# A change to a kernel

A Trainium2 kernel in raw Bass. Each change is traced through the code before it is run; then its result is given, and at the end why.

## The inputs

The reference program's inputs, by name, type and shape:

~~~text
x: float32 [16, 128, 256]
ctx_2048: float32 [16, 128, 256]
mask_BxS2_ff1: float32 [16, 128]
L0_attn_Wq: float32 [256, 256]
L0_attn_bq: float32 [256]
L0_attn_Bq: float32 [16, 256]
L0_attn_Aq: float32 [256, 16]
L0_attn_Wk: float32 [256, 256]
L0_attn_bk: float32 [256]
L0_attn_Bk: float32 [16, 256]
L0_attn_Ak: float32 [256, 16]
L0_attn_Wv: float32 [256, 256]
L0_attn_bv: float32 [256]
L0_attn_Bv: float32 [16, 256]
L0_attn_Av: float32 [256, 16]
L0_attn_Wo: float32 [256, 256]
L0_attn_bo: float32 [256]
L0_attn_Bo: float32 [16, 256]
L0_attn_Ao: float32 [256, 16]
L0_xattn_ssm_kernel: float32 [16, 256]
L0_xattn_D: float32 [16]
L0_ffn_W: float32 [256, 256]
L0_ffn_gate_w: float32 [8, 256]
L0_ffn_A: float32 [8, 16, 256]
L0_ffn_B: float32 [8, 256, 16]
L1_attn_W_K: float32 [16, 128, 256]
L1_attn_W_Q: float32 [16, 128, 256]
L1_attn_W_V: float32 [16, 128, 256]
L1_attn_W_O: float32 [256, 2048]
L1_xattn_Wq: float32 [256, 256]
L1_xattn_bq: float32 [256]
L1_xattn_Wk: float32 [256, 256]
L1_xattn_bk: float32 [256]
L1_xattn_Wv: float32 [256, 256]
L1_xattn_bv: float32 [256]
L1_xattn_Wqf: float32 [64, 16]
L1_xattn_Wkf: float32 [64, 16]
L1_xattn_Wo: float32 [256, 256]
L1_xattn_bo: float32 [256]
L1_ffn_sim_matrix: float32 [256, 32]
L1_ffn_gates: float32 [32]
L1_ffn_w_q: float32 [32, 64, 256]
L1_ffn_w_k: float32 [32, 64, 256]
L1_ffn_w_v: float32 [32, 64, 256]
L1_ffn_o_weights: float32 [32, 64, 256]
~~~

## The kernel

This version passes the check below. Parts that the changes do not touch are left out, as marked.

~~~python
from contextlib import ExitStack
import concourse.bass as bass
from concourse import mybir
F32 = mybir.dt.float32
F32R = mybir.dt.float32r
ALU = mybir.AluOpType
ACT = mybir.ActivationFunctionType
AX = mybir.AxisListType.X
P = 128
NB = 16
G = 4
NG = NB // G
D = 256
DC = D // P
# ... lines 15 to 18 left out
class Chain:
    def __init__(self, eng, sem, it, per):
        self.eng, self.sem, self.it, self.per, self.n = eng, sem, it, per, 0
    def done(self, ins):
        self.n += 1
        ins.then_inc(self.sem, 1)
        self.eng.wait_ge(self.sem, self.it * self.per + self.n)
# ... lines 26 to 31 left out
def pair(t, *index):
    return t[0][index], t[1][index]
class Program:
    def __init__(self, nc, io):
        self.nc, self.io = nc, io
        self.sems = []
    def sem(self, name):
        self.sems.append(self.nc.alloc_semaphore(name=name))
        return self.sems[-1]
# ... lines 41 to 44 left out
class Norm:
    def __init__(self, pr, ctx):
        nc = pr.nc
        self.nc, self.pr = nc, pr
        sb = lambda n, shape, dt: ctx.enter_context(nc.sbuf_tensor(f"norm_{n}", shape, dt))
# ... lines 50 to 54 left out
        sem = lambda n: nc.alloc_semaphore(name=f"norm_{n}")
# ... lines 56 to 71 left out
    def vector_stats(self, dve, it):
        nc, x = self.nc, self.pr.x
        g = it % NG if isinstance(it, int) else it
# ... lines 75 to 84 left out
    def vector_apply(self, dve, it):
        nc, x = self.nc, self.pr.x
        g = it % NG if isinstance(it, int) else it
        dve.wait_ge(self.s_pool, self.done(it))
        for j in range(G):
            last = nc.vector.tensor_scalar(self.xn[:, j, :], x[:, g * G + j, :], self.meanvar[:, j, 0:1],
                                           self.rstd[:, j:j + 1], ALU.subtract, ALU.mult)
# ... lines 92 to 101 left out
    def hi_chunk(self, act, it, c, bank, hi):
        act.wait_ge(self.s_tr, DC * (self.done(it) - 1) + c + 1)
        self.nc.scalar.copy(hi[:, c, :], bank[:, :]).then_inc(self.s_hi, 1)
    def lo_chunk(self, dve, it, c, bank, hi, lo):
        dve.wait_ge(self.s_hi, DC * (self.done(it) - 1) + c + 1)
        self.nc.vector.tensor_tensor(lo[:, c, :], bank[:, :], hi[:, c, :].bitcast(F32), ALU.subtract)\
# ... lines 108 to 112 left out
    def scalar_hi(self, act, it, out=None):
# ... lines 114 to 118 left out
def stage_lora_attention(pr):
    nc, io, x, banks = pr.nc, pr.io, pr.x, pr.banks
    H, HD, R = 16, 16, 16
# ... lines 122 to 126 left out
    with ExitStack() as ctx:
        sb = lambda n, shape, dt=F32: ctx.enter_context(nc.sbuf_tensor(f"la_{n}", shape, dt))
        sem = lambda n: pr.sem(f"la_{n}")
# ... lines 130 to 142 left out
        VW = 2 * HD
        at = 2 * GH * NPAIR
        v = pr.shared[:, at:at + 2 * G * H * VW].rearrange("p (i j h c) -> p i j h c", i=2, j=G, h=H)
# ... lines 146 to 149 left out
        at += 2 * G * H * VW
        prob, probT = [pr.shared[:, at + 4 * P * n:at + 4 * P * (n + m)].rearrange("p (i s k) -> p i s k", i=m, s=4)
# ... lines 152 to 169 left out
        block = ctx.enter_context(nc.Block())
# ... lines 171 to 177 left out
        def wait(eng, event, count):
            if count > 0:
                eng.wait_ge(event, count)
        def load_x(eng, t):
            eng.dma_start(x[:, t * G:(t + 1) * G, :],
# ... lines 183 to 198 left out
        def _(pool):
# ... lines 200 to 211 left out
            PIECES = [(d, half) for d in range(CONV_C) for half in range(2)]
            FIRST = N - U - len(PIECES)
# ... lines 214 to 223 left out
            for n in range(N - 1):
# ... lines 225 to 230 left out
                if FIRST <= n < FIRST + len(PIECES):
                    if n == FIRST:
                        pool.wait_ge(pr.conv_loaded, 16 * 4)
                    conv_piece(*PIECES[n - FIRST])
# ... lines 235 to 387 left out
        def _(act):
# ... lines 389 to 403 left out
            def keep_v(t, half, bank):
                act.wait_ge(v_ps, 2 * t + half + 1)
                wait(act, av_ps, U * (t - 1))
                src = bank[:, :].rearrange("p (j h e d) -> p j h e d", j=2, e=2, d=HD)
                own = v[:, t % 2, 2 * half:2 * half + 2].rearrange("p j (h e) c -> p j h e c", e=2)
                for e in range(2):
                    last = nc.scalar.copy(own[:, :, :, e, e * HD:(e + 1) * HD], src[:, :, :, e])
# ... lines 411 to 419 left out
            def keep_o(b):
                act.wait_ge(av_ps, RG * (b + 1))
                wait(act, o_ps, b - 1)
                nc.scalar.copy(oT[0][:, b % 2, :, :], b_v[:, 0:D].rearrange("p (c t) -> p c t", c=DC))\
# ... lines 424 to 444 left out
            for m, n in enumerate((0, 1, 2, 3)):
                act.wait_ge(w_f32, ORDER.index(n) + 1)
                nc.scalar.copy(w[0][:, n], w_raw[:, n]).then_inc(w_hi, 1)
# ... lines 448 to 471 left out
        def _(dve):
# ... lines 473 to 484 left out
            def o_rest(b):
                dve.wait_ge(ot_hi, b + 1)
                nc.vector.tensor_tensor(oT[1][:, b % 2, :, :], b_v[:, 0:D].rearrange("p (c t) -> p c t", c=DC),
                                        oT[0][:, b % 2, :, :].bitcast(F32), ALU.subtract).then_inc(ot_lo, 1)
# ... lines 489 to 512 left out
            for m, n in enumerate(ORDER):
# ... lines 514 to 519 left out
            for n in range(4):
# ... lines 521 to 524 left out
                nc.vector.tensor_tensor(w[1][:, n], w_raw[:, n], w[0][:, n].bitcast(F32), ALU.subtract)\
# ... lines 526 to 555 left out
CONV_H, CONV_C = 16, 8
NPAIR = CONV_C * (CONV_C + 1) // 2
OFF = [d * CONV_C - d * (d - 1) // 2 for d in range(CONV_C)]
GH = G * CONV_H
def conv_input(pr, i):
    return pr.kt[:, :, bass.ds(i * GH, GH), :]
def conv_products(pr, eng, i, distances=range(1, CONV_C)):
    own = conv_input(pr, i)
    for d in distances:
        last = eng.tensor_tensor(pr.kk[:, :, :, OFF[d]:OFF[d] + CONV_C - d], own[:, :, :, 0:CONV_C - d],
                                 own[:, :, :, d:CONV_C], ALU.mult)
    return last
def conv_squares(pr, eng, i):
    own = conv_input(pr, i)
    return eng.tensor_tensor(pr.kk[:, :, :, 0:CONV_C], own, own, ALU.mult)
# ... lines 571 to 574 left out
def stage_long_conv(pr):
    nc, io, x, banks = pr.nc, pr.io, pr.x, pr.banks
    H, C = CONV_H, CONV_C
# ... lines 578 to 584 left out
    with ExitStack() as ctx:
        sb = lambda n, shape, dt=F32: ctx.enter_context(nc.sbuf_tensor(f"lc_{n}", shape, dt))
        sem = lambda n: pr.sem(f"lc_{n}")
# ... lines 588 to 597 left out
        block = ctx.enter_context(nc.Block())
# ... lines 599 to 604 left out
        def schedule(eng, body):
            body(0, True, False)
            with eng.Fori(1, NG - 1) as it:
# ... lines 608 to 610 left out
        def _(pool):
            pool.wait_ge(pr.le_hi, 2)
            nc.gpsimd.tensor_tensor(pr.le_w[1], pr.le_w32[:], pr.le_w[0].bitcast(F32), ALU.subtract)
            nc.gpsimd.tensor_tensor(pr.le_u[1][:], pr.le_u32[:], pr.le_u[0][:].bitcast(F32), ALU.subtract)
# ... lines 615 to 619 left out
            with pool.Fori(2, NG) as it:
# ... lines 621 to 623 left out
        def _(pe):
            def conv(i, first=False):
                if not first:
                    pe.wait_ge(kk_ok, 2 * i)
                    pe.wait_ge(sq_ok, i)
                for g, heads in enumerate(GROUPS):
                    lo_bank, hi_bank = b_c[2 * (g % 2)], b_c[2 * (g % 2) + 1]
                    pe.wait_ge(c_ok, BASE + i * NGR + g - 1)
                    for n, h in enumerate(heads):
# ... lines 633 to 640 left out
            def sum_slots(i):
                for s in range(C):
                    pe.wait_ge(yq_ok, i * C + s + 1)
                    for j in range(G):
                        for half in range(HALF):
                            first = (half * G + j) * H
                            last = nc.tensor.matmul(
                                b_x[j // 2][:, (j % 2) * D + half * P:(j % 2) * D + half * P + P],
                                yq[:, s, first:first + H, :], pr.ident[:], is_transpose=True,
# ... lines 650 to 652 left out
            def group(i, first, last):
                if not last:
                    conv(i + 1)
                if not first:
                    pe.wait_ge(x_ok, i * G)
                if last:
                    pe.wait_ge(norm.s_hi, DC * norm.done(i))
                    norm.tensor_transpose(pe, NG)
                sum_slots(i)
                if not last:
                    norm.tensor_transpose(pe, i + 1)
            conv(0, first=True)
            norm.tensor_transpose(pe, 0)
            schedule(pe, group)
        @block.scalar
        def _(act):
            def squares(i):
                nc.scalar.activation(kk[:, :, :, 0:C], conv_input(pr, i), ACT.Square).then_inc(sq_ok, 1)
            def keep_conv(i):
                buf = y[:, i % 2, :].rearrange("p (a bh n) -> p a bh n", a=HALF, n=NPAIR)
                for g, heads in enumerate(GROUPS):
                    act.wait_ge(c_ps, i * NGR + g + 1)
                    for half in range(HALF):
                        src = b_c[2 * (g % 2) + half][:, 0:len(heads) * N]
                        dst = buf[:, half].rearrange("p (b h) n -> p h b n", h=H)[:, heads[0]:heads[-1] + 1]
                        ins = nc.scalar.copy(dst, src.rearrange("p (h b n) -> p h b n", b=G, n=NPAIR))
                    ins.then_inc(c_ok, 1)
            def group(i, first, more):
                if not first:
                    act.wait_ge(yq_ok, i * C)
                keep_conv(i + 1)
                if more:
                    squares(i + 2)
                act.wait_ge(yq_ok, (i + 1) * C)
                norm.scalar_hi(act, i + 1, xT)
            act.sem_inc(c_ok, BASE)
            act.wait_ge(pr.le_loaded, 16 * 3)
            nc.scalar.copy(pr.le_w[0], pr.le_w32[:]).then_inc(pr.le_hi, 1)
            nc.scalar.copy(pr.le_u[0][:], pr.le_u32[:]).then_inc(pr.le_hi, 1)
# ... lines 692 to 694 left out
            group(0, True, True)
            with act.Fori(1, NG - 2) as it:
                group(it, False, True)
            group(NG - 2, False, False)
            norm.scalar_hi(act, NG)
        @block.vector
        def _(dve):
# ... lines 702 to 706 left out
            def group(i, first, last):
                if not last:
                    dve.wait_ge(c_ps, (i + 1) * NGR)
                    conv_products(pr, nc.vector, i + 1, range(1, VECTOR_D[0 if first else 1]))\
                        .then_inc(kk_ok, 1)
                if not first:
                    add_sums(i - 1)
                if last:
                    dve.wait_ge(x_ok, G)
                norm.vector_stats(dve, NG if last else i + 1)
                dve.wait_ge(norm.s_hi, DC * norm.done(i))
                norm.vector_apply(dve, NG if last else i + 1)
                dve.wait_ge(c_ok, BASE + (i + 1) * NGR)
                yv = y[:, i % 2, :].rearrange("p (bh n) -> p bh n", n=NPAIR)
                qv = xT[:].rearrange("p a (bh c) -> p (a bh) c", c=C)
                for s in range(C):
                    if not first:
                        dve.wait_ge(slot_ps, (i - 1) * C + s + 1)
                    ins = nc.vector.tensor_tensor(yq[:, s, :, s:C], yv[:, :, OFF[s]:OFF[s] + C - s],
                                                  qv[:, :, 0:C - s], ALU.mult)
                    if s > 0:
                        d = C - s
                        ins = nc.vector.tensor_tensor(yq[:, s, :, 0:s], yv[:, :, OFF[d]:OFF[d] + s],
                                                      qv[:, :, d:C], ALU.mult)
                    ins.then_inc(yq_ok, 1)
                if last:
# ... lines 733 to 738 stand in the diff
    W = D + E * R + E
    b_p, b_o, b_h = banks[0:2], banks[2:6], banks[6:8]
    w, up = pr.le_w, pr.le_u
    with ExitStack() as ctx:
        sb = lambda n, shape, dt=F32: ctx.enter_context(nc.sbuf_tensor(f"le_{n}", shape, dt))
        sem = lambda n: pr.sem(f"le_{n}")
        norm = pr.norm
        norm.enter_stage(2, 1, b_p)
        h = pr.h_or_w[:].rearrange("p (b n) -> p b n", b=NB)
        logit = sb("logit", [P, NB, E])
        stat = sb("stat", [P, 4, NB])
        prob = sb("prob", [P, NB, E])
        left = sb("left", [P, NB, E])
        is_best = sb("is_best", [P, NB, E])
        order = pr.le_order[:].unsqueeze(1).to_broadcast([P, NB, E])
# ... lines 754 to 792 stand in the diff
                pe.wait_ge(norm.s_lo, DC * norm.split(it))
                for j in range(G):
                    pe.wait_ge(main_ok, it * G + j + 1)
                    for c in range(DC):
                        last = product(nc, b_o[j][:, 0:W], pair(norm.xT, slice(None), c, slice(j * P, j * P + P)),
                                       pair(w, slice(None), c), c == 0, c == DC - 1)
                    last.then_inc(p_ps, 1)
            products(0)
            with pe.Fori(1, NG) as it:
# ... lines 802 to 811 left out
            for it in range(NG):
                if it + 1 < NG:
                    turn(it + 1)
                if it == T_TURN:
                    norm.tensor_transpose(pe, NG)
                pe.wait_ge(h_lo, it + 1)
                for j in range(G):
                    pe.wait_ge(x_ok, it * G + j + 1)
                    product(nc, b_o[j][:, 0:D], pair(hT, slice(None), it % 2, slice(j * P, j * P + P)),
# ... lines 821 to 841 stand in the diff
                act.wait_ge(h_ps, it + 1)
# ... lines 843 to 850 stand in the diff
                for j in range(G):
                    dve.wait_ge(h_ok, it * G + j + 1)
                    nc.vector.tensor_tensor(x[:, it * G + j, :], b_o[j][:, 0:D], x[:, it * G + j, :], ALU.add)
                    nc.vector.tensor_copy(logit[:, bass.ds(it * G + j, 1), :],
                                          b_o[j][:, D + E * R:W].unsqueeze(1)).then_inc(main_ok, 1)
            dve.sem_inc(main_ok, G)
            dve.sem_inc(x_ok, G)
            with dve.Fori(0, NG - 1) as it:
# ... lines 859 to 862 left out
            dve.wait_ge(main_ok, G + NB)
# ... lines 864 to 866 left out
            nc.vector.tensor_tensor(logit[:], logit[:], per_e(stat[:, 0, :]), ALU.subtract).then_inc(d_ok, 1)
# ... lines 868 to 891 left out
            def low(it):
                dve.wait_ge(h_hi, it + 1)
                nc.vector.tensor_tensor(hT[1][:, it % 2], b_h[it % 2][:, :], hT[0][:, it % 2].bitcast(F32),
                                        ALU.subtract).then_inc(h_lo, 1)
# ... lines 896 to 898 left out
            low(0)
            for it in range(NG):
# ... lines 901 to 903 left out
                if it + 1 < NG:
                    low(it + 1)
                if it == T_TURN:
                    norm.vector_lo(dve, NG)
                for j in range(G):
                    dve.wait_ge(o_ps, it * G + j + 1)
                    nc.vector.tensor_tensor(x[:, it * G + j, :], b_o[j][:, 0:D], x[:, it * G + j, :],
                                            ALU.add).then_inc(x_ok, 1)
                if it == 0:
                    dve.wait_ge(x_ok, G + G)
                    norm.vector_stats(dve, NG)
# ... lines 915 to 921 stand in the diff
    VH = 4
    SCALE = HD ** -0.5
    b_p, b_s, b_t, b_z, b_o = banks[0:2], banks[2:4], banks[4], banks[5], banks[6:8]
    with ExitStack() as ctx:
        sb = lambda n, shape, dt=F32: ctx.enter_context(nc.sbuf_tensor(f"wa_{n}", shape, dt))
        sem = lambda n: pr.sem(f"wa_{n}")
        norm = pr.norm
        norm.enter_stage(3, 2, b_p)
        xT = norm.xT
        wq, wk, wv = [tuple(t[:].rearrange("p (c n) -> p c n", c=DC) for t in pr.wide[n]) for n in range(3)]
        wo = tuple(t[:].rearrange("p (h n) -> p h n", h=H) for t in pr.wide[3])
# ... lines 933 to 939 stand in the diff
        prob = sb("prob", [P, 2, G, P])
        probT = sb("probT", [P, 2, G, P])
        z = [t[:].rearrange("p (n t) -> p n t", n=2) for t in pr.le_w_or_z]
        loaded = sem("masks_loaded")
        q_ps, q_ok, k_ps, k_ok = sem("q_in_psum"), sem("q_ready"), sem("k_in_psum"), sem("k_ready")
        v_ps, v_ok = sem("v_in_psum"), sem("v_ready")
        s_ps, masked_ok = sem("scores_in_psum"), sem("scores_masked")
        max_ok, exp_ok = sem("negmax_ready"), sem("exps_ready")
        r_ok, prob_ok = sem("rsum_ready"), sem("probs_ready")
        t_ps, t_ok = sem("probsT_in_psum"), sem("probsT_ready")
# ... lines 950 to 956 stand in the diff
        def in_range(h, last):
            return h < H or not last
        def v_units(t, last):
            units = V_UNITS.get(t, []) if t < H - 2 or not last else []
            return units[:1], units[1:]
# ... lines 962 to 967 stand in the diff
            def normalise(n, s):
                pool.wait_ge(r_ok, BASE + n + 1)
                nc.gpsimd.tensor_tensor(prob[:, s], prob[:, s], rsum[:, s, :].unsqueeze(2).to_broadcast([P, G, P]),
                                        ALU.mult).then_inc(prob_ok, 1)
            def group(it, last):
                for t in range(H):
                    if in_range(t + 1, last):
                        normalise(it * H + t + 1, (t + 1) % 2)
                    if t == T_STATS:
# ... lines 977 to 983 stand in the diff
        def _(pe):
            def scores(n, s):
                pe.wait_ge(q_ok, BASE + n + 1)
                pe.wait_ge(k_ok, BASE + n + 1)
                pe.wait_ge(masked_ok, BASE + n - 1)
                for j in range(G):
                    t = slice(j * P, (j + 1) * P)
                    last = nc.tensor.matmul(b_s[s][:, t], q[:, s, t], k[:, s, t], start=True, stop=True)
                last.then_inc(s_ps, 1)
            def project_q(n, h, v_before):
                cols = slice(h * HD, (h + 1) * HD)
                pe.wait_ge(q_ok, BASE + n)
                pe.wait_ge(v_ok, BASE + v_before)
                for c in range(DC):
                    last = product(nc, b_p[0][:, :], pair(wq, slice(None), c, cols), pair(xT, slice(None), c),
                                   c == 0, c == DC - 1)
                last.then_inc(q_ps, 1)
            def project_k(n, h):
                cols = slice(h * HD, (h + 1) * HD)
                pe.wait_ge(k_ok, BASE + n)
                for c in range(DC):
# ... lines 1005 to 1011 stand in the diff
                g, j = divmod(unit, G)
                pe.wait_ge(q_ok, BASE + q_before)
                pe.wait_ge(v_ok, BASE + n)
                for c in range(DC):
                    last = product(nc, b_p[0][:, :], pair(xT, slice(None), c, slice(j * P, (j + 1) * P)),
                                   pair(wv, slice(None), c, slice(g * VH * HD, (g + 1) * VH * HD)),
# ... lines 1018 to 1025 left out
            def weigh(it, h):
                n = it * H + h
                g, m = divmod(h, VH)
                pe.wait_ge(t_ok, BASE + n + 1)
                pe.wait_ge(v_ok, BASE + it * H + G * (g + 1))
                pe.wait_ge(z_lo, BASE + n)
                for j in range(G):
                    last = nc.tensor.matmul(b_z[:, j * P:(j + 1) * P], v[:, g % 2, j, m * HD:(m + 1) * HD],
                                            probT[:, h % 2, j, :], start=True, stop=True)
# ... lines 1035 to 1040 stand in the diff
                    last = product(nc, b_o[j // 2][:, (j % 2) * D:(j % 2) * D + D],
                                   pair(z, slice(None), h % 2, slice(j * P, (j + 1) * P)),
                                   pair(wo, slice(None), h), h == 0 and j % 2 == 0, h == H - 1)
                last.then_inc(o_ps, 1)
            def group(it, last):
                n_v = G
                for t in range(H):
                    n = it * H + t
                    early, late = v_units(t, last)
                    turning = t == H - 2 and not last
# ... lines 1051 to 1057 stand in the diff
                    if t >= 1 and not (early and t < H - 2):
# ... lines 1059 to 1066 stand in the diff
                        pe.wait_ge(q_ok, BASE + it * H + H)
                        pe.wait_ge(v_ok, BASE + it * H + H)
                        pe.wait_ge(k_ok, BASE + it * H + H)
                        norm.tensor_transpose(pe, it + 1)
                    weigh(it, t)
                    for unit in late:
                        values(it * H + n_v, unit % H, it * H + H + 1)
                        n_v += 1
                    if t == H - 1:
                        if not last:
                            project_k(n + 2, 1)
                            project_q(n + 2, 1, it * H + n_v)
                        project(it, t)
# ... lines 1080 to 1086 stand in the diff
            scores(0, 0)
# ... lines 1088 to 1094 stand in the diff
        def _(act):
            def exps(n, s):
                act.wait_ge(max_ok, BASE + n + 1)
                for j in range(G):
                    last = nc.scalar.activation(prob[:, s, j, :], prob[:, s, j, :], ACT.Exp,
                                                bias=negmax[:, s, j:j + 1], scale=SCALE,
                                                accum_out=sums[:, s, j:j + 1])
                last.then_inc(exp_ok, 1)
            def keep_q(n, s):
# ... lines 1104 to 1112 stand in the diff
            def group(it, last):
                for t in range(H):
                    n = it * H + t
                    early, late = v_units(t, last)
                    if in_range(t + 2, last) and t < H - 2:
                        keep_q(n + 2, t % 2)
                    if in_range(t + 1, last):
                        exps(n + 1, (t + 1) % 2)
                    if t == H - 2 and not last:
                        keep_q(n + 2, t % 2)
                    for unit in early:
                        keep_v(it, unit)
                    if t == T_TURN:
                        norm.scalar_hi(act, it + 1)
                    act.wait_ge(z_ps, BASE + n + 1)
                    act.wait_ge(o_ps, BASE + n - 1)
                    nc.scalar.copy(z[0][:, t % 2, :], b_z[:, :]).then_inc(z_hi, 1)
                    for unit in late:
# ... lines 1131 to 1146 stand in the diff
        def _(dve):
            def row_max(n, s, chain):
                dve.wait_ge(s_ps, BASE + n + 1)
                dve.wait_ge(t_ps, BASE + n - 1)
                nc.vector.tensor_tensor(prob[:, s], b_s[s][:, :].rearrange("p (j k) -> p j k", j=G),
                                        causal[:].unsqueeze(1).to_broadcast([P, G, P]), ALU.add)\
                    .then_inc(masked_ok, 1)
# ... lines 1154 to 1165 left out
            def group(it, last):
                chain = Chain(dve, chain_s, it, H)
                chain.n = 1
                for t in range(H):
                    n = it * H + t
                    if in_range(t + 1, last):
                        row_max(n + 1, (t + 1) % 2, chain)
                    if in_range(t + 2, last) and t < H - 1:
                        keep_k(n + 2, t % 2)
                    dve.wait_ge(t_ps, BASE + n + 1)
                    dve.wait_ge(z_ps, BASE + n - 1)
                    nc.vector.tensor_copy(probT[:, t % 2], b_t[:, :].rearrange("p (j k) -> p j k", j=G))\
# ... lines 1178 to 1183 stand in the diff
                        norm.vector_stats(dve, it + 1)
                    if t == T_APPLY:
                        norm.vector_apply(dve, it + 1)
                    if t == T_TURN:
                        norm.vector_lo(dve, it + 1)
                    dve.wait_ge(z_hi, n + 1)
                    nc.vector.tensor_tensor(z[1][:, t % 2, :], b_z[:, :], z[0][:, t % 2, :].bitcast(F32),
                                            ALU.subtract).then_inc(z_lo, 1)
                    if t == H - 1 and not last:
                        keep_k(n + 2, t % 2)
                dve.wait_ge(o_ps, BASE + it * H + H)
                for j in range(G):
                    nc.vector.tensor_tensor(x[:, it * G + j, :], b_o[j // 2][:, (j % 2) * D:(j % 2) * D + D],
                                            x[:, it * G + j, :], ALU.add).then_inc(x_ok, 1)
                if not last:
                    chain.n -= 1
                chain.close()
# ... lines 1201 to 1213 stand in the diff
    nc = pr.nc
    W = D + P + 8
    with ExitStack() as ctx:
        sb = lambda c, n, shape, dt=F32: c.enter_context(nc.sbuf_tensor(n, shape, dt))
        pr.le_w_or_z = (sb(ctx, "le_w_or_z_hi", [P, 2 * GT], F32R), sb(ctx, "le_w_or_z_lo", [P, 2 * GT], F32R))
        pr.le_w = [t[:, 0:DC * W].rearrange("p (c n) -> p c n", c=DC) for t in pr.le_w_or_z]
        pr.le_u = (sb(ctx, "le_u_hi", [P, D], F32R), sb(ctx, "le_u_lo", [P, D], F32R))
        pr.le_order = sb(ctx, "le_order", [P, 8])
        with ExitStack() as conv:
# ... lines 1223 to 1226 left out
            pr.shared = sb(conv, "v_or_conv", [P, 6 * GH * NPAIR])
            pr.kk = pr.shared[:, 0:2 * GH * NPAIR].rearrange("p (a bh n) -> p a bh n", a=2, n=NPAIR)
            stage_lora_attention(pr)
            pr.release_semaphores()
            pr.le_w32 = sb(conv, "le_w32", [P, DC, W])
            pr.le_u32 = sb(conv, "le_u32", [P, D])
            stage_long_conv(pr)
# ... lines 1234 to 1239 stand in the diff
def linear_attention(pr, ctx, mix):
    nc, io, x, banks = pr.nc, pr.io, pr.x, pr.banks
    H, HD, F = 16, 16, 64
    RG = 4
    T = H // 2
    VW = 2 * HD
    b_p, b_v, b_f, b_kv, b_nd = banks[0], banks[1], pr.psum[:, 2:2 + RG, :], banks[6], banks[7]
    sb = lambda n, shape, dt=F32: ctx.enter_context(nc.sbuf_tensor(f"li_{n}", shape, dt))
    both = lambda n, shape: (sb(f"{n}_hi", shape, F32R), sb(f"{n}_lo", shape, F32R))
    sem = lambda n: pr.sem(f"li_{n}")
    norm = pr.norm
    norm.enter_stage(4, 3, [b_p] * 2)
    w32 = pr.h_or_w[:].rearrange("p (w c n) -> p w c n", w=4, c=DC)
# ... lines 1253 to 1266 left out
    kv = sb("kv", [P, 2, T, 2, 2, HD])
# ... lines 1268 to 1289 left out
    def wait(eng, event, count):
        if count > 0:
            eng.wait_ge(event, count)
# ... lines 1293 to 1324 left out
    def tensor_program(pe):
# ... lines 1326 to 1373 left out
        def numerators_and_denominators(n):
# ... lines 1375 to 1378 left out
            for part in range(2):
                for m in range(DC):
                    for r in range(RG):
                        at = (part * DC + m) * P
                        last = nc.tensor.matmul(b_nd[32 * r:32 * r + 32, at:at + P],
# ... lines 1384 to 1397 left out
        def early(n):
# ... lines 1399 to 1412 left out
            for part, at in MIX_AT.items():
                if n == at:
                    pe.wait_ge(mix.kept if part else qT_ok, DC * part if part else DC * NG)
                    turn_x(NG + part, 0)
        def late(n):
# ... lines 1418 to 1433 left out
            for part, at in MIX_AT.items():
                if n == at:
# ... lines 1436 to 1481 left out
    def scalar_program(act):
        def keep_kt(t):
# ... lines 1484 to 1486 left out
            nc.scalar.copy(kt[0][:, t % 2].rearrange("p c (b t) -> p c b t", b=G), kt32[:, :, t * G:(t + 1) * G])\
# ... lines 1488 to 1500 left out
        def keep_key_values(n):
            act.wait_ge(kv_ps, n + 1)
            src = b_kv.rearrange("p (t e k d) -> p t e k d", t=T, e=2, k=2)
            for e in range(2):
                rows = slice(F * e, F * e + F)
                ins = nc.scalar.copy(kv[rows, n % 2, :, :, e, :], src[rows, :, e])
# ... lines 1507 to 1511 left out
        def keep_o(n):
            act.wait_ge(o_ok, n + 1)
            wait(act, o_ps, n - 1)
            nc.scalar.copy(oT[0][:, n % 2], o[:]).then_inc(ot_hi, 1)
        act.wait_ge(pr.w_loaded, 16)
        for n in (Q, K, V, O):
            nc.scalar.copy(w[0][:, n], w32[:, n]).then_inc(w_hi, 1)
# ... lines 1519 to 1529 left out
        for n in range(NB):
# ... lines 1531 to 1541 left out
            for part, at in MIX_AT.items():
                if n == at:
# ... lines 1544 to 1555 left out
            for part, at in MIX_AT.items():
                if n == at:
# ... lines 1558 to 1560 left out
    def vector_program(dve):
        def kt_rest(t):
            dve.wait_ge(kt_hi, t + 1)
            nc.vector.tensor_tensor(kt[1][:, t % 2].rearrange("p c (b t) -> p c b t", b=G),
                                    kt32[:, :, t * G:(t + 1) * G],
                                    kt[0][:, t % 2].bitcast(F32).rearrange("p c (b t) -> p c b t", b=G),
                                    ALU.subtract).then_inc(kt_lo, 1)
        def keep_values(n):
            dve.wait_ge(v_ps, n + 1)
            wait(dve, kv_ps, n - 1)
            nc.vector.tensor_tensor(va[:, n % 2, :, 0:HD], b_v[:, 0:D].rearrange("p (h d) -> p h d", h=H),
# ... lines 1572 to 1584 left out
        def o_rest(n):
            dve.wait_ge(ot_hi, n + 1)
            nc.vector.tensor_tensor(oT[1][:, n % 2], o[:], oT[0][:, n % 2].bitcast(F32), ALU.subtract)\
# ... lines 1588 to 1593 left out
        for i, n in enumerate((Q, K, V, O)):
            dve.wait_ge(w_hi, i + 1)
            nc.vector.tensor_tensor(w[1][:, n], w32[:, n], w[0][:, n].bitcast(F32), ALU.subtract).then_inc(w_lo, 1)
# ... lines 1597 to 1662 left out
class ExpertMix:
    E, H, K = 32, 64, 16
    RG = P // E
    LOW = -3e38
    def __init__(self, pr, ctx):
        nc = pr.nc
        self.nc, self.pr = nc, pr
        E, H, RG = self.E, self.H, self.RG
        sb = lambda n, shape, dt=F32: ctx.enter_context(nc.sbuf_tensor(f"em_{n}", shape, dt))
        sem = lambda n: pr.sem(f"em_{n}")
# ... lines 1673 to 1721 left out
        io = self.pr.io
# ... lines 1723 to 1762 left out
    def vector_tail_var(self, dve, first, last, n):
        dve.wait_ge(self.s_stats, last)
        for j in range(first, last):
# ... lines 1766 to 1768 left out
        self.nc.vector.tensor_scalar(self.rstd[:, first:last], self.meanvar[:, first:last, 1], EPS, None, ALU.add)\
            .then_inc(self.s_var, 1)
    def vector_tail_apply(self, dve, first, last, n):
        dve.wait_ge(self.s_rstd, n)
        for j in range(first, last):
            ins = self.nc.vector.tensor_scalar(self.xn[:, j, :], self.pr.x[:, NB - G + j, :],
                                               self.meanvar[:, j, 0:1], self.rstd[:, j:j + 1],
                                               ALU.subtract, ALU.mult)
# ... lines 1777 to 1796 left out
    def tensor_program(self, pe):
        nc, pr, banks = self.nc, self.pr, self.pr.banks
        E, H = self.E, self.H
# ... lines 1800 to 1834 left out
        for n in range(4):
            c, half = divmod(n, 2)
            for m in range(8):
                at = (8 * half + m) * D + c * P
                last = self.mix(banks[n], m, self.w[:, 0, at:at + P])
            last.then_inc(self.v_ps, 1)
        for n in range(4):
            for m in range(8):
                at = (8 * n + m) * P
                last = self.mix(banks[4 + n], m, self.w[:, 1, at:at + P])
# ... lines 1845 to 1879 left out
    def scalar_program(self, act):
        nc, banks = self.nc, self.pr.banks
        act.wait_ge(self.simT_ps, 1)
        nc.scalar.copy(self.sim[:], banks[6][:, 0:DC * self.E].rearrange("p (c e) -> p c e", c=DC))\
# ... lines 1884 to 1886 left out
        nc.scalar.copy(self.xT[:, :, NB - G:NB - 1, :], early.rearrange("p c (b t) -> p c b t", b=3))\
            .then_inc(self.kept, 1)
        act.wait_ge(self.rep_tail, 2)
        nc.scalar.copy(self.xT[:, :, NB - 1, :], late).then_inc(self.kept, 1)
        act.wait_ge(self.exp_in, 1)
        nc.scalar.activation(self.weight[:], self.gated[:], ACT.Exp, bias=self.small[:, 0:1]).then_inc(self.exp_ok, 1)
        for n in (0, 2):
            act.wait_ge(self.v_ps, n + 1)
            for out, own in self.v_banks(n):
                last = nc.scalar.copy(out, own)
            last.then_inc(self.v_ok[0], 1)
        for n in (0, 2):
            act.wait_ge(self.o_ps, n + 1)
            nc.scalar.copy(*self.o_bank(n)).then_inc(self.o_ok[0], 1)
        for n in (0, 2):
            act.wait_ge(self.h_ps, n + 1)
            nc.scalar.copy(*self.h_bank(n)).then_inc(self.h_ok[0], 1)
    def vector_program(self, dve):
# ... lines 1905 to 1922 left out
        chain.done(nc.vector.scalar_tensor_tensor(logit[:], banks[4][0:NB, 0:E], self.repn[:, 0:1], self.sig[:],
                                                  ALU.mult, ALU.subtract))
# ... lines 1925 to 1967 left out
def stage_linear_attention_and_expert_mix(pr):
    nc = pr.nc
    with ExitStack() as ctx:
        mix = ExpertMix(pr, ctx)
        li_sync, li_gpsimd, li_tensor, li_scalar, li_vector = linear_attention(pr, ctx, mix)
        block = ctx.enter_context(nc.Block())
# ... lines 1974 to 1994 left out
    nc, io = pr.nc, pr.io
# ... lines 1996 to 2001 left out
def build(nc, io, stages):
    pr = Program(nc, io)
    with ExitStack() as ctx:
        pr.x = ctx.enter_context(nc.sbuf_tensor("x", [P, NB, D], F32))
        pr.ident = ctx.enter_context(nc.sbuf_tensor("ident", [P, P], F32))
        pr.wait_slot = ctx.enter_context(nc.sbuf_tensor("wait_slot", [1, 1], F32))
        pr.minus_half = ctx.enter_context(nc.sbuf_tensor("minus_half", [P, G], F32))
        pr.psum = ctx.enter_context(nc.psum_tensor("bank", [P, 8, 512], F32))
        pr.banks = [pr.psum[:, n, :] for n in range(8)]
        pr.norm = Norm(pr, ctx)
        pr.h_or_w = ctx.enter_context(nc.sbuf_tensor("h_or_w", [P, 2 * DC * D + 2 * 512], F32))
        pr.x_loaded = [pr.sem(f"x_loaded{t}") for t in range(NG)]
        pr.const_ok = pr.sem("consts_ready")
        pr.conv_loaded = nc.alloc_semaphore(name="conv_consts_loaded")
# ... lines 2016 to 2021 stand in the diff
                pr.release_semaphores()
        if stages < len(STAGES):
            store_output(pr)
STAGES = [first_layer_and_wide_attention, stage_linear_attention_and_expert_mix]
def kernel(**inputs):
    import numpy as np
    import concourse.bacc as bacc
# ... lines 2029 to 2044 left out
    r["l0_qk_bias"] = np.stack([a[f"L0_attn_b{n}"][rows].reshape(DC, P).T for n in "qk"], axis=1)
# ... lines 2046 to 2056 left out
    wide = [chunks(a[f"L1_attn_W_{n}"].reshape(-1, D).T).reshape(P, -1) for n in "QKV"]
    wide.append(a["L1_attn_W_O"].T.reshape(16, P, D).transpose(1, 0, 2).reshape(P, -1))
    r["wide_w"] = np.stack(wide)
# ... lines 2060 to 2064 left out
    for n, name in enumerate("qk"):
# ... lines 2066 to 2068 left out
    r["li_bqk"] = np.stack([a[f"L1_xattn_b{n}"].reshape(DC, P).T for n in "qk"], axis=1)
# ... lines 2070 to 2079 left out
    arrays, io = {}, {}
# ... lines 2081 to 2083 left out
        io[name] = nc.dram_tensor(f"in_{name}", v.shape, mybir.dt.from_np(v.dtype), kind="ExternalInput").ap()
# ... lines 2085 to 2088 left out
~~~

## The check

Each version is built for the chip and then run in the instruction-level simulator with its race detector on. The run must end, and the outputs must be finite and agree with the reference within bounds. A version can fail by a data race, a semaphore race, a deadlock, NaN or inf, wrong values, a read of memory that it has not written, or a refusal by the build. The simulator fills memory that was never written with NaN and refuses most reads of bytes that still belong to an earlier tile.

## Change 1, to the kernel above

~~~diff
--- before.py
+++ after.py
@@ -733,6 +733,15 @@
                     norm.vector_lo(dve, NG)
                     add_sums(i)
             schedule(dve, group)
+def wide_part(t, n, b):
+    if n == 3:
+        return t.rearrange("p (b c n) -> p b c n", b=4, c=DC)[:, b]
+    return t.rearrange("p (c n) -> p c n", c=DC)[:, :, b * WIDE_CHUNK:(b + 1) * WIDE_CHUNK]
+def split_high(pr, n, b, raw):
+    return pr.nc.scalar.copy(wide_part(pr.wide[n][0][:], n, b), raw)
+def split_low(pr, eng, n, b, raw):
+    return eng.tensor_tensor(wide_part(pr.wide[n][1][:], n, b), raw,
+                             wide_part(pr.wide[n][0][:], n, b).bitcast(F32), ALU.subtract)
 def stage_lora_experts(pr):
     nc, io, x, banks = pr.nc, pr.io, pr.x, pr.banks
     E, R, TOP, ALPHA = 8, 16, 2, 16.0
@@ -754,39 +763,31 @@
         rank = sb("rank", [P, NB, E])
         hw = sb("hw", [P, G, E * R])
         hT = (sb("hT_hi", [P, 2, G * P], F32R), sb("hT_lo", [P, 2, G * P], F32R))
-        RING = 4
-        raw = [sb(f"raw{n}", [P, WIDE_CHUNK]) for n in range(RING)]
+        PIECES = [(n, 0) for n in range(3)]
+        raw = [pr.wide_v[:, 0, 0:2, :], pr.wide_v[:, 0, 2:4, :], sb("raw", [P, DC, WIDE_CHUNK])[:]]
         p_ps, main_ok, h_ok = sem("proj_in_psum"), sem("main_added"), sem("h_kept")
         d_ok, e_ok, hw_ok = sem("logits_ready"), sem("exps_ready"), sem("hw_ready")
         h_ps, h_hi, h_lo = sem("hT_in_psum"), sem("hT_hi_ready"), sem("hT_ready")
         o_ps, x_ok = sem("out_in_psum"), sem("x_updated")
         chain_s = sem("vector_chain")
-        wide_in = [sem(f"wide_loaded{n}") for n in range(RING)]
+        wide_in = [sem(f"wide_loaded{n}") for n in range(len(PIECES))]
         wide_hi, wide_lo = sem("wide_hi"), sem("wide_ready")
         block = ctx.enter_context(nc.Block())
         T_TURN = NG - 1
-        PIECES = (0, 3, 6, 9, 11)
-        pieces = [(n, at) for n in range(4) for at in range(0, WIDE_COLS, WIDE_CHUNK)]
         @block.sync
         def _(sp):
-            for n, (m, at) in enumerate(pieces):
-                if n >= RING:
-                    sp.wait_ge(wide_lo, n - RING + 1)
-                sp.dma_start(raw[n % RING][:], io["wide_w"][m, :, at:at + WIDE_CHUNK]).then_inc(wide_in[n % RING], 16)
+            for i, (n, b) in enumerate(PIECES):
+                sp.dma_start(raw[i], wide_part(io["wide_w"][n], n, b)).then_inc(wide_in[i], 16)
+            for i, (n, b) in enumerate(WIDE_EARLY):
+                sp.dma_start(pr.wide_raw[i], wide_part(io["wide_w"][n], n, b)).then_inc(pr.wide_in, 16)
         @block.gpsimd
         def _(pool):
-            def low_parts(first, last):
-                for n in range(first, last):
-                    m, at = pieces[n]
-                    hi, lo = [t[:, at:at + WIDE_CHUNK] for t in pr.wide[m]]
-                    pool.wait_ge(wide_hi, n + 1)
-                    nc.gpsimd.tensor_tensor(lo, raw[n % RING][:], hi.bitcast(F32), ALU.subtract).then_inc(wide_lo, 1)
             for it in range(1, NG):
                 norm.pool_rstd(pool, it)
-                low_parts(PIECES[it - 1], PIECES[it])
-            low_parts(PIECES[NG - 1], len(pieces) - 2)
+                pool.wait_ge(wide_hi, it)
+                pool.wait_ge(main_ok, G + (it - 1) * G + 1)
+                split_low(pr, nc.gpsimd, *PIECES[it - 1], raw[it - 1]).then_inc(wide_lo, 1)
             norm.pool_rstd(pool, NG)
-            low_parts(len(pieces) - 2, len(pieces))
         @block.tensor
         def _(pe):
             def products(it):
@@ -821,21 +822,17 @@
                             (up[0][:], up[1][:]), True, True).then_inc(o_ps, 1)
         @block.scalar
         def _(act):
-            def high_parts(first, last):
-                for n in range(first, last):
-                    m, at = pieces[n]
-                    act.wait_ge(wide_in[n % RING], 16 * (n // RING + 1))
-                    nc.scalar.copy(pr.wide[m][0][:, at:at + WIDE_CHUNK], raw[n % RING][:]).then_inc(wide_hi, 1)
             for it in range(NG):
                 if it > 0:
                     norm.scalar_hi(act, it)
-                high_parts(PIECES[it], PIECES[it + 1])
+                if it < len(PIECES):
+                    act.wait_ge(wide_in[it], 16)
+                    split_high(pr, *PIECES[it], raw[it]).then_inc(wide_hi, 1)
                 for j in range(G):
                     act.wait_ge(p_ps, it * G + j + 1)
                     nc.scalar.copy(h[:, it * G + j, :], b_o[j][:, D:D + E * R]).then_inc(h_ok, 1)
             act.wait_ge(d_ok, 1)
             nc.scalar.activation(prob[:], logit[:], ACT.Exp).then_inc(e_ok, 1)
-            high_parts(PIECES[NG], len(pieces) - 2)
             for it in range(NG):
                 if it == T_TURN:
                     norm.scalar_hi(act, NG)
@@ -843,8 +840,6 @@
                 if it >= 2:
                     act.wait_ge(o_ps, (it - 1) * G)
                 nc.scalar.copy(hT[0][:, it % 2], b_h[it % 2][:, :]).then_inc(h_hi, 1)
-                if it < 2:
-                    high_parts(len(pieces) - 2 + it, len(pieces) - 1 + it)
         @block.vector
         def _(dve):
             def keep(it):
@@ -915,7 +910,9 @@
                 if it == 1:
                     norm.vector_apply(dve, NG)
 WIDE_COLS = 4096
-WIDE_CHUNK = 1024
+WIDE_CHUNK = 512
+WIDE_EARLY = [(2, 1), (3, 0)]
+WIDE_LATE = [(0, 1), (1, 1), (2, 2), (3, 1), (0, 2), (1, 2), (2, 3), (3, 2), (0, 3), (1, 3), (3, 3)]
 def stage_wide_attention(pr):
     nc, io, x, banks = pr.nc, pr.io, pr.x, pr.banks
     H, HD = 16, 128
@@ -933,7 +930,7 @@
         causal = sb("causal", [P, P])
         q = sb("q", [P, 2, GT])
         k = sb("k", [P, 2, GT])
-        v = sb("v", [P, 2, G, VH * HD])
+        v = pr.wide_v
         negmax = sb("negmax", [P, 2, G])
         sums = sb("sums", [P, 2, G])
         rsum = sb("rsum", [P, 2, G])
@@ -950,7 +947,17 @@
         z_ps, z_hi, z_lo = sem("z_in_psum"), sem("z_hi_ready"), sem("z_ready")
         o_ps, x_ok = sem("out_in_psum"), sem("x_updated")
         chain_s = sem("vector_chain")
+        wide_in = [sem(f"wide_loaded{n}") for n in range(2)]
+        wide_hi, wide_lo = sem("wide_hi"), sem("wide_ready")
         block = ctx.enter_context(nc.Block())
+        pieces = WIDE_EARLY + WIDE_LATE
+        NE = len(WIDE_EARLY)
+        ring = pr.h_or_w[:].rearrange("p (s c n) -> p s c n", s=2, c=DC)
+        raws = pr.wide_raw + [ring[:, i % 2] for i in range(len(WIDE_LATE))]
+        SPLIT_AT = {0: 4, 1: 5, 2: 6, 3: 7, 5: 8, 6: 9, 7: 10, 8: 11, 9: 12}
+        def piece_ready(pe, it, n, b):
+            if isinstance(it, int) and it == 0 and (n, b) in pieces:
+                pe.wait_ge(wide_lo, pieces.index((n, b)) + 1)
         V_UNITS = {t: [t + G] for t in range(H - G)}
         V_UNITS |= {H - 2: [H, H + 1], H - 1: [H + 2, H + 3]}
         T_STATS, T_APPLY, T_TURN = 4, 5, H - 3
@@ -962,6 +969,11 @@
         @block.sync
         def _(sp):
             sp.dma_start(causal[:], io["causal"]).then_inc(loaded, 16)
+            for i, (n, b) in enumerate(WIDE_LATE):
+                if i >= 2:
+                    sp.wait_ge(wide_lo, NE + i - 1)
+                sp.dma_start(ring[:, i % 2], wide_part(io["wide_w"][n], n, b)).then_inc(wide_in[i % 2], 16)
+            sp.wait_ge(wide_lo, len(pieces))
             sp.dma_start(pr.h_or_w[:], io["li_w"]).then_inc(pr.w_loaded, 16)
         @block.gpsimd
         def _(pool):
@@ -977,7 +989,8 @@
                         norm.pool_rstd(pool, it + 1)
             pool.sem_inc(prob_ok, BASE)
             normalise(0, 0)
-            with pool.Fori(0, NG - 1) as it:
+            group(0, False)
+            with pool.Fori(1, NG - 1) as it:
                 group(it, False)
             group(NG - 1, True)
         @block.tensor
@@ -1005,7 +1018,10 @@
                     last = product(nc, b_p[1][:, :], pair(wk, slice(None), c, cols), pair(xT, slice(None), c),
                                    c == 0, c == DC - 1)
                 last.then_inc(k_ps, 1)
-            def qk(n, h, v_before):
+            def qk(it, n, h, v_before):
+                if h % VH == 0:
+                    piece_ready(pe, it, 0, h // VH)
+                    piece_ready(pe, it, 1, h // VH)
                 project_q(n, h, v_before)
                 project_k(n, h)
             def values(n, unit, q_before):
@@ -1035,6 +1051,8 @@
                 last.then_inc(z_ps, 1)
             def project(it, h):
                 pe.wait_ge(z_lo, BASE + it * H + h + 1)
+                if h % VH == 0:
+                    piece_ready(pe, it, 3, h // VH)
                 if h == 0:
                     pe.wait_ge(x_ok, ONE + it * G)
                 for j in range(G):
@@ -1051,7 +1069,7 @@
                     if in_range(t + 1, last):
                         scores(n + 1, (t + 1) % 2)
                     if in_range(t + 2, last) and t < H - 2:
-                        qk(n + 2, (t + 2) % H, it * H + n_v)
+                        qk(it, n + 2, (t + 2) % H, it * H + n_v)
                     if t >= 1 and early and t < H - 2:
                         project(it, t - 1)
                     turn(n, t % 2)
@@ -1059,8 +1077,10 @@
                         project(it, t - 1)
                     if turning:
                         pe.wait_ge(norm.s_lo, DC * norm.split(it + 1))
-                        qk(n + 2, 0, it * H + n_v)
+                        qk(it, n + 2, 0, it * H + n_v)
                     for unit in early:
+                        if unit % G == 0 and unit < H:
+                            piece_ready(pe, it, 2, unit // G)
                         values(it * H + n_v, unit % H, it * H + min(t + 3, H + 1))
                         n_v += 1
                     if t == T_TURN:
@@ -1080,7 +1100,7 @@
             for event in (s_ps, t_ps, z_ps, o_ps):
                 pe.sem_inc(event, BASE)
             pe.wait_ge(norm.s_lo, DC * norm.split(0))
-            qk(0, 0, 0)
+            qk(0, 0, 0, 0)
             values(0, 0, 1)
             project_k(1, 1)
             values(1, 1, 1)
@@ -1088,7 +1108,8 @@
             project_q(1, 1, 2)
             values(2, 2, 2)
             values(3, 3, 2)
-            with pe.Fori(0, NG - 1) as it:
+            group(0, False)
+            with pe.Fori(1, NG - 1) as it:
                 group(it, False)
             group(NG - 1, True)
         @block.scalar
@@ -1104,9 +1125,14 @@
                 act.wait_ge(q_ps, n + 1)
                 act.wait_ge(s_ps, BASE + n - 1)
                 nc.scalar.copy(q[:, s, :], b_p[0][:, :]).then_inc(q_ok, 1)
+            def high(i):
+                act.wait_ge(pr.wide_in if i < NE else wide_in[(i - NE) % 2], 16 * NE if i < NE else 16 * ((i - NE) // 2 + 1))
+                split_high(pr, *pieces[i], raws[i]).then_inc(wide_hi, 1)
             def keep_v(it, unit):
                 g, j = divmod(unit, G)
                 act.wait_ge(v_ps, it * H + unit + 1)
+                if isinstance(it, int) and it == 0 and unit == G:
+                    act.wait_ge(wide_lo, NE)
                 if g >= 2:
                     act.wait_ge(z_ps, BASE + it * H + VH * (g - 1))
                 nc.scalar.copy(v[:, g % 2, j, :], b_p[0][:, :]).then_inc(v_ok, 1)
@@ -1131,16 +1157,23 @@
                         keep_v(it, unit)
                     if t == H - 1 and not last:
                         keep_q(n + 2, t % 2)
+                    if isinstance(it, int) and it == 0 and t in SPLIT_AT:
+                        high(SPLIT_AT[t])
             for event in (exp_ok, q_ok, v_ok):
                 act.sem_inc(event, BASE)
+            high(0)
+            high(1)
             keep_q(0, 0)
             keep_v(0, 0)
             keep_v(0, 1)
+            high(2)
             keep_q(1, 1)
+            high(3)
             keep_v(0, 2)
             keep_v(0, 3)
             exps(0, 0)
-            with act.Fori(0, NG - 1) as it:
+            group(0, False)
+            with act.Fori(1, NG - 1) as it:
                 group(it, False)
             group(NG - 1, True)
         @block.vector
@@ -1178,6 +1211,8 @@
                         .then_inc(t_ok, 1)
                     if in_range(t + 1, last):
                         inverse_sums(n + 1, (t + 1) % 2)
+                    if isinstance(it, int) and it == 0 and t - 1 in SPLIT_AT:
+                        low(SPLIT_AT[t - 1])
                     if t == T_STATS:
                         if last:
                             dve.wait_ge(x_ok, ONE + G)
@@ -1201,13 +1236,21 @@
             for event in (masked_ok, max_ok, k_ok, r_ok, t_ok, z_lo):
                 dve.sem_inc(event, BASE)
             dve.sem_inc(x_ok, ONE)
+            def low(i):
+                dve.wait_ge(wide_hi, i + 1)
+                split_low(pr, nc.vector, *pieces[i], raws[i]).then_inc(wide_lo, 1)
+            low(0)
+            low(1)
             keep_k(0, 0)
             keep_k(1, 1)
             first = Chain(dve, chain_s, 0, 1)
             dve.wait_ge(loaded, 16)
             row_max(0, 0, first)
+            low(2)
+            low(3)
             inverse_sums(0, 0)
-            with dve.Fori(0, NG - 1) as it:
+            group(0, False)
+            with dve.Fori(1, NG - 1) as it:
                 group(it, False)
             group(NG - 1, True)
 def first_layer_and_wide_attention(pr):
@@ -1234,6 +1277,8 @@
             pr.release_semaphores()
         pr.wide = [tuple(sb(ctx, f"wide{n}_{part}", [P, WIDE_COLS], F32R) for part in ("hi", "lo"))
                    for n in range(4)]
+        pr.wide_v = sb(ctx, "wa_v", [P, 2, 4, 512])
+        pr.wide_raw = [pr.wide_v[:, 1, 2 * i:2 * i + 2, :] for i in range(2)]
         stage_lora_experts(pr)
         pr.release_semaphores()
         stage_wide_attention(pr)
@@ -2016,6 +2061,7 @@
         pr.le_loaded = nc.alloc_semaphore(name="le_weights_loaded")
         pr.le_hi = nc.alloc_semaphore(name="le_weights_hi")
         pr.w_loaded = nc.alloc_semaphore(name="li_w_loaded")
+        pr.wide_in = nc.alloc_semaphore(name="wide_early_loaded")
         for stage in STAGES[:stages]:
             stage(pr)
             if stage is not STAGES[-1]:
~~~

### Trace

1. Hunks in order.
 - Helper `wide_part` gives views [P, 2, 512] of a weight; `split_high` and `split_low` write its two parts through them.
 - Experts stage: the four-slot `raw` ring goes. `raw` becomes two views of `pr.wide_v[:, 0]` plus one new 4 KiB tensor, with three `wide_in` semaphores. SP also loads two early pieces into `pr.wide_raw` on `pr.wide_in`.
 - Experts pool, scalar: one piece per trip; pool also waits on `main_ok`.
 - `WIDE_CHUNK` 512, `WIDE_EARLY`, `WIDE_LATE`.
 - Attention stage: `v = pr.wide_v`, four semaphores, ring over `pr.h_or_w`, `SPLIT_AT`, `piece_ready`; `group(0, False)` peeled on pool, PE, scalar, vector; `high`/`low` inserted.
 - Allocation of `pr.wide_v` (16 KiB), `pr.wide_raw`, `pr.wide_in`.

2. Layout. For n = 0..2, "(c n)" gives c = 2, n = 2048, and chunk b takes columns 512b..512b+511, heads 4b..4b+3 of 128 columns. For n = 3, "(b c n)" gives 4 x 2 x 512, so block b is 1024 contiguous columns, heads 4b..4b+3 of 256 columns. Both match `wq`/`wk`/`wv` and `wo`. The lists hold 3 + 2 + 11 = 16 distinct (n, b), so all 4 x 4 blocks are written. All operands are in SBUF, on scalar, pool or vector, legal there.

3. Space. Experts stage own tensors: `raw` 4096, `hT` 8192, `hw` 2048, five [NB, E] tensors 2560, `stat` 256: 17152 bytes. Attention own tensors, without `v`: `causal` 512, `q` 4096, `k` 4096, `prob` and `probT` 8192, three small ones 96: 16992. The experts stage is thus 160 bytes above the attention peak, which with `v` already fitted. Common part: x 16384, `ident` 512, small 64, `h_or_w` 8192, `le_w_or_z` 8192, `le_u` 2048, `le_order` 32, wide 131072, `wide_v` 16384: 182880. Sum 200032 plus `Norm`. The Trainium skill's SBUF page leaves 224 - 16, about 208 KiB. `Norm` may take about 12,800. Its lines 50 to 54 are left out; `xn` is 4096 and an `xT` pair would be 8192, leaving about 500 for statistics of perhaps 160. The printed lines show no overflow.

4. Experts stage ordering. Scalar trip it = 0: `act.wait_ge(wide_in[0], 16)`, copy, `wide_hi` 1. Trips 1 and 2 do likewise; trip 3 is excluded by `it < len(PIECES)`. Pool it = 1: `wide_hi` 1, then `main_ok` G + 1 = 5. Vector gives G by `sem_inc`, then 5 after the first j of `keep` for trip 0. Does that add a cycle? Pool has already issued `pool_rstd(1)`, and rstd(2) should not be needed until vector trip 1. The last wait is 4 + 8 + 1 = 13, reached in `keep` for trip 2. Lines 859 to 862 hide the exact interleave; the printed `Fori(0, NG - 1)` and `it * G + j` give no reason for trip it to need rstd(it + 2).

5. Early loads across stages. They write `wide_v[:, 1]`, disjoint from `raw[0]`, `raw[1]` in `wide_v[:, 0]`. Two DMAs share `pr.wide_in`, and the Trainium skill's DMA page warns that an intermediate count says nothing about which bytes landed. `high(0)` and `high(1)` both wait for `16 * NE` = 32, the full total, so the warning is met. The semaphore comes from `nc.alloc_semaphore`, outside `pr.sems`, so `release_semaphores` should not take it.

6. Does `keep_v` overwrite raw data? Units 0..3 write `v[:, 0]`, whose pieces were consumed in the earlier block. Unit 4 writes `v[:, 1, 0]` and in group 0 first meets `act.wait_ge(wide_lo, NE)` = 2: `low(0)`, `low(1)` have then read both halves, having themselves waited for `wide_hi` 1 and 2. Units 5..7 follow on the same engine.

7. Ring. Late piece i uses slot i % 2. At i = 2 SP waits `wide_lo` 3, meaning piece index 2 (late 0) is done; at i = 10 it waits 11, meaning index 10 (late 8). `high` waits `wide_in[(i - NE) % 2]` at 16, 32 and so on; only one DMA per slot semaphore is in flight, because each successor waits for `low`. `sp.wait_ge(wide_lo, 13)` precedes the `li_w` load over the same bytes. The `h` reader of that buffer belongs to the previous block.

8. PE waits against `pieces` indices.
 - Head 4 at t = 2: indices 2, 3, `wide_lo` 4. Head 8 at t = 6: 8, whose `low(7)` is at vector t = 4. Head 12 at t = 10: 12, `low(11)` at t = 9.
 - Values unit 4 at t = 0: 1; unit 8 at t = 4: 5, `low(4)` at t = 1; unit 12 at t = 8: 9, `low(8)` at t = 6.
 - `project` head 0: 2; head 4: 6; head 8: 10, `low(9)` at t = 7; head 12 at t = 13: 13, `low(12)` at t = 10.
 Every first reader waits, and `wide_lo` implies the high part.

9. Deadlock in the prologue? Scalar does high 0, 1, then `keep_q(0, 0)`, two `keep_v`, high 2, `keep_q(1, 1)`, high 3, two `keep_v`, `exps(0, 0)`. Vector does low 0, 1, `keep_k` twice, `row_max(0, 0)`, low 2, 3, `inverse_sums(0, 0)`. `low(3)` needs `wide_hi` 4, behind `keep_q(1, 1)`; PE's `project_q(1, 1, 2)` needs `v_ok` 2 and `q_ok` 1, both earlier on scalar. `exps` needs `max_ok` from `row_max`, ahead of low 2. No cycle.

10. Deadlock in group 0? `high(6)` at scalar t = 2 needs a DMA behind `wide_lo` 5, from `low(4)` at vector t = 1, which needs `high(4)` at scalar t = 0 and `t_ps` of t = 1. `high(7)` at t = 3 needs `low(5)` at vector t = 2. `high(8)` at t = 5 needs `low(6)` at t = 3. `high(10)` at t = 7 needs `low(8)` at t = 6, which needs `high(8)` at t = 5 and PE's turn at t = 6; PE there waits for 8, given at vector t = 4. `high(12)` at t = 9 needs `low(10)` at t = 8. Each chain goes backwards, and each `low` stands ahead of vector's `z_hi` wait in its trip.

11. Peeling. Trips 0, then 1 and 2, then 3 on four engines; SP has no group loop. `isinstance(it, int) and it == 0` keeps loop variables and trip 3 out. `low` is defined after vector's `group` but before its call. In group 0, `qk(it, n + 2, 0, ...)` asks for (0, 0) and (1, 0), absent from `pieces`: no wait, already split in the earlier stage. `Chain` with it = 0 keeps its arithmetic.

12. Weighing. No fault found. The riskiest new access is `keep_v` unit 4 over the early raw pieces, closed by `act.wait_ge(wide_lo, NE)`. Remaining doubt: the SBUF total within about half a KiB of the limit, with `Norm` unprinted, and the hidden vector loop behind pool's new `main_ok` wait. The forecast is a pass.

Verdict before the run: it passes the check (chance of passing: 82 in 100).

### Result

The version passed the check.

## Why change 1 passed

A near version failed with a semaphore race:

~~~text
SemaphoreRace: Activation (I-7560) waits for semaphore $116 wide_early_loaded >= 16, which can be met by SP (I-3986) (incremented it to 16) and also by SP (I-3987) (incremented it to 32): on hardware the wait may pass after either.
~~~

From that version to this one:

~~~diff
--- before.py
+++ after.py
@@ -1127,5 +1127,5 @@
                 nc.scalar.copy(q[:, s, :], b_p[0][:, :]).then_inc(q_ok, 1)
             def high(i):
-                act.wait_ge(*((pr.wide_in, 16 * (i + 1)) if i < NE else (wide_in[(i - NE) % 2], 16 * ((i - NE) // 2 + 1))))
+                act.wait_ge(pr.wide_in if i < NE else wide_in[(i - NE) % 2], 16 * NE if i < NE else 16 * ((i - NE) // 2 + 1))
                 split_high(pr, *pieces[i], raws[i]).then_inc(wide_hi, 1)
             def keep_v(it, unit):
~~~

The easiest place to break is `pr.wide_in`. In the experts block SP issues both `WIDE_EARLY` loads on that one semaphore, 16 each, with no wait between them. `high(0)` in the next stage reads `pr.wide_raw[0]`.

The near version waited for `16 * (i + 1)`, so `high(0)` waited for 16. The message names that wait: Activation on `wide_early_loaded >= 16`, which SP (I-3986) or SP (I-3987) can meet.

The Trainium skill's DMA page gives the chip's rule: each DMA's engines finish independently, and two DMAs in flight on one semaphore can fill each other's count. At 16 the first piece may therefore be incomplete. Stale data on a chip was not run.

This version waits for `16 * NE` = 32 for both early pieces. That is the sum of all increments on the semaphore, so only both loads complete can reach it.

The late pieces keep separate sums safely. `wide_in` alternates by slot, and SP's `sp.wait_ge(wide_lo, NE + i - 1)` holds a slot's next load until its last piece has been read, so one load per semaphore is in flight. The reuse of the early bytes by `v` is closed by `act.wait_ge(wide_lo, NE)` before unit 4.

The trace in hindsight. The forecast was right. Step 5 decided it: `high(0)` and `high(1)` both wait for 32, the full total of two loads of 16. Steps 6 and 7 closed the reuse of the early bytes and of the ring. The result settles two open doubts: the SBUF space of step 3, where `Norm` is not printed, and the new `main_ok` wait of step 4, which rested on left-out lines of the vector loop. Step 5's remark on `release_semaphores` also rested on unprinted lines.

To carry over. When several DMAs without waits between them increment one semaphore, check that every wait on it is for the sum of all of them and every reader stands behind such a wait, its own or through another engine's, or that each load in flight has its own semaphore. A wait for 16 does not identify the first load.
